# Adaptive FFN kernel: reordered PSUM ring tiles and ScalarE steps, with the shared-LoRA low-half work moved to GpSimd

A Trainium2 kernel in raw Bass, reviewed for correctness before it was run.

## The reference

~~~python
import numpy as np
import jax
import jax.numpy as jnp
def _softmax(x, axis=-1):
    return jax.nn.softmax(x, axis=axis)
def _gelu(x):
    return jax.nn.gelu(x, approximate=True)
def _silu(x):
    return jax.nn.silu(x)
def _sigmoid(x):
    return jax.nn.sigmoid(x)
def _layernorm(x, axis=-1, eps=1e-05):
    m = jnp.mean(x, axis=axis, keepdims=True)
    v = jnp.var(x, axis=axis, keepdims=True)
    return (x - m) / jnp.sqrt(v + eps)
def _scatter_add(tgt, idx, src, axis=0):
    return tgt.at[idx].add(src)
def _segment_sum(src, seg, n):
    return jax.ops.segment_sum(src, seg, n)
kernel_name = 'mk_adaln_ffn_d2_seqx_r8_9b0f8c'
def setup_inputs(seed: int=0):
    np.random.seed(seed)
    _w = jnp.asarray
    def _rec_inputs():
        import jax
        import jax.numpy as jnp
        _rk = jax.random.key(seed)
        x = -0.000125 + 0.9999 * jax.random.normal(jax.random.fold_in(_rk, 1), (64, 32, 512), jnp.float32)
        _lenS = 32 - jax.random.randint(jax.random.fold_in(_rk, 7), (64,), 0, max(1, 32 // 4) + 1, jnp.int32)
        _lenS2 = 32 - jax.random.randint(jax.random.fold_in(_rk, 8), (64,), 0, max(1, 32 // 4) + 1, jnp.int32)
        cond_128 = 0.0061147 + 1.02565 * jax.random.normal(jax.random.fold_in(_rk, 11), (64, 128), jnp.float32)
        fside_S_0 = -0.022604 + 0.987366 * jax.random.normal(jax.random.fold_in(_rk, 12), (32,), jnp.float32)
        return (x, cond_128, fside_S_0)
    x, cond_128, fside_S_0 = _rec_inputs()
    def _L0_cond_setup():
        import jax, jax.numpy as jnp
        import numpy as np
        K = 8
        T = 1.0
        D_EMBD = 128
        IN_C = 32
        OUT_C = 32
        BS = 32
        H = 512
        HID = 128
        key = jax.random.key(seed)
        ks = jax.random.split(key, 10)
        s = lambda fan_in: 1.0 / np.sqrt(fan_in)
        return {'x': jax.random.normal(ks[0], (BS, IN_C, H), dtype=jnp.float32), 'embedding': jax.random.normal(ks[1], (BS, D_EMBD), dtype=jnp.float32), 'W0': jax.random.normal(ks[2], (D_EMBD, HID), dtype=jnp.float32) * s(D_EMBD), 'b0': jnp.zeros((HID,), dtype=jnp.float32), 'W1': jax.random.normal(ks[3], (HID, HID), dtype=jnp.float32) * s(HID), 'b1': jnp.zeros((HID,), dtype=jnp.float32), 'W2': jax.random.normal(ks[4], (HID, K), dtype=jnp.float32) * s(HID), 'b2': jnp.zeros((K,), dtype=jnp.float32), 'weight': jax.random.normal(ks[5], (K, OUT_C, IN_C, 1), dtype=jnp.float32) * s(IN_C), 'bias_k': jax.random.normal(ks[6], (K, OUT_C), dtype=jnp.float32) * 0.1}
    _L0_cond_all = _L0_cond_setup()
    _L0_cond_in = {k: v for k, v in _L0_cond_all.items() if k in ('W0', 'b0', 'W1', 'b1', 'W2', 'b2', 'weight', 'bias_k')}
    del _L0_cond_all
    def _L0_ffn_setup():
        import jax, jax.numpy as jnp
        import numpy as np
        GROUP_SIZE = 128
        def dequantize(imatrix, scales, zeros, group_size, out_dtype):
            rs = jnp.repeat(scales, group_size, axis=0)
            rz = jnp.repeat(zeros, group_size, axis=0)
            return ((imatrix.astype(rs.dtype) - rz.astype(rs.dtype)) * rs).astype(out_dtype)
        key = jax.random.key(seed)
        ks = jax.random.split(key, 10)
        H, I, G = (512, 1792, GROUP_SIZE)
        B, S = (4, 256)
        x = jax.random.normal(ks[0], (B, S, H), dtype=jnp.float32)
        gate_w = jax.random.randint(ks[1], (H, I), 0, 16, dtype=jnp.int32)
        gate_z = jax.random.randint(ks[2], (H // G, I), 0, 16, dtype=jnp.int32)
        gate_s = jax.random.uniform(ks[3], (H // G, I), dtype=jnp.float32) * 0.01
        up_w = jax.random.randint(ks[4], (H, I), 0, 16, dtype=jnp.int32)
        up_z = jax.random.randint(ks[5], (H // G, I), 0, 16, dtype=jnp.int32)
        up_s = jax.random.uniform(ks[6], (H // G, I), dtype=jnp.float32) * 0.01
        down_w = jax.random.randint(ks[7], (I, H), 0, 16, dtype=jnp.int32)
        down_z = jax.random.randint(ks[8], (I // G, H), 0, 16, dtype=jnp.int32)
        down_s = jax.random.uniform(ks[9], (I // G, H), dtype=jnp.float32) * 0.01
        return {'x': x, 'gate_w': gate_w, 'gate_z': gate_z, 'gate_s': gate_s, 'up_w': up_w, 'up_z': up_z, 'up_s': up_s, 'down_w': down_w, 'down_z': down_z, 'down_s': down_s}
    _L0_ffn_all = _L0_ffn_setup()
    _L0_ffn_in = {k: v for k, v in _L0_ffn_all.items() if k in ('gate_w', 'gate_z', 'gate_s', 'up_w', 'up_z', 'up_s', 'down_w', 'down_z', 'down_s')}
    del _L0_ffn_all
    def _L1_cond_setup():
        import jax, jax.numpy as jnp
        import numpy as np
        from jax import lax
        N, C_IN, L = (32, 32, 512)
        C_OUT, K, GROUPS = (32, 9, 4)
        C_DIM, PAD, STRIDE = (128, 4, 1)
        key = jax.random.key(seed)
        k1, k2, k3, k4, k5 = jax.random.split(key, 5)
        x = jax.random.normal(k1, (N, C_IN, L), dtype=jnp.float32)
        c = jax.random.normal(k2, (N, C_DIM), dtype=jnp.float32)
        weight = jax.random.normal(k3, (C_OUT, C_IN // GROUPS, K), dtype=jnp.float32)
        c_weight = jax.random.normal(k4, (C_OUT, C_DIM), dtype=jnp.float32)
        bias = jax.random.normal(k5, (C_OUT,), dtype=jnp.float32)
        return {'x': x, 'c': c, 'weight': weight, 'c_weight': c_weight, 'bias': bias}
    _L1_cond_all = _L1_cond_setup()
    _L1_cond_in = {k: v for k, v in _L1_cond_all.items() if k in ('weight', 'c_weight')}
    del _L1_cond_all
    def _L1_ffn_setup():
        import jax, jax.numpy as jnp
        import numpy as np
        B, T, D_IN, D_OUT = (8, 256, 512, 512)
        N_LORAS, RANK = (16, 32)
        SCALING = 1.0
        key = jax.random.key(seed)
        ks = jax.random.split(key, 8)
        std = 1.0 / D_IN ** 0.5
        x = jax.random.normal(ks[0], (B, T, D_IN), dtype=jnp.float32)
        idx = jax.random.randint(ks[1], (B,), 0, N_LORAS)
        gate = jax.nn.one_hot(idx, N_LORAS, dtype=jnp.float32)
        kernel = jax.random.normal(ks[2], (D_IN, D_OUT), dtype=jnp.float32) * std
        bias = jnp.zeros((D_OUT,), dtype=jnp.float32)
        lora_A = jax.random.normal(ks[3], (N_LORAS, RANK, D_IN), dtype=jnp.float32) * std
        lora_B = jax.random.normal(ks[4], (N_LORAS, D_OUT, RANK), dtype=jnp.float32) * 0.01
        lora_A_shared = jax.random.normal(ks[5], (RANK, D_IN), dtype=jnp.float32) * std
        lora_B_shared = jax.random.normal(ks[6], (D_OUT, RANK), dtype=jnp.float32) * 0.01
        return {'x': x, 'gate': gate, 'kernel': kernel, 'bias': bias, 'lora_A': lora_A, 'lora_B': lora_B, 'lora_A_shared': lora_A_shared, 'lora_B_shared': lora_B_shared}
    _L1_ffn_all = _L1_ffn_setup()
    _L1_ffn_in = {k: v for k, v in _L1_ffn_all.items() if k in ('gate', 'kernel', 'bias', 'lora_A', 'lora_B', 'lora_A_shared', 'lora_B_shared')}
    del _L1_ffn_all
    return {'x': x, 'cond_128': cond_128, 'fside_S_0': fside_S_0, 'L0_cond_W0': _L0_cond_in['W0'], 'L0_cond_b0': _L0_cond_in['b0'], 'L0_cond_W1': _L0_cond_in['W1'], 'L0_cond_b1': _L0_cond_in['b1'], 'L0_cond_W2': _L0_cond_in['W2'], 'L0_cond_b2': _L0_cond_in['b2'], 'L0_cond_weight': _L0_cond_in['weight'], 'L0_cond_bias_k': _L0_cond_in['bias_k'], 'L0_ffn_gate_w': _L0_ffn_in['gate_w'], 'L0_ffn_gate_z': _L0_ffn_in['gate_z'], 'L0_ffn_gate_s': _L0_ffn_in['gate_s'], 'L0_ffn_up_w': _L0_ffn_in['up_w'], 'L0_ffn_up_z': _L0_ffn_in['up_z'], 'L0_ffn_up_s': _L0_ffn_in['up_s'], 'L0_ffn_down_w': _L0_ffn_in['down_w'], 'L0_ffn_down_z': _L0_ffn_in['down_z'], 'L0_ffn_down_s': _L0_ffn_in['down_s'], 'L1_cond_weight': _L1_cond_in['weight'], 'L1_cond_c_weight': _L1_cond_in['c_weight'], 'L1_ffn_gate': _L1_ffn_in['gate'], 'L1_ffn_kernel': _L1_ffn_in['kernel'], 'L1_ffn_bias': _L1_ffn_in['bias'], 'L1_ffn_lora_A': _L1_ffn_in['lora_A'], 'L1_ffn_lora_B': _L1_ffn_in['lora_B'], 'L1_ffn_lora_A_shared': _L1_ffn_in['lora_A_shared'], 'L1_ffn_lora_B_shared': _L1_ffn_in['lora_B_shared']}
def reference(x, cond_128, fside_S_0, L0_cond_W0, L0_cond_b0, L0_cond_W1, L0_cond_b1, L0_cond_W2, L0_cond_b2, L0_cond_weight, L0_cond_bias_k, L0_ffn_gate_w, L0_ffn_gate_z, L0_ffn_gate_s, L0_ffn_up_w, L0_ffn_up_z, L0_ffn_up_s, L0_ffn_down_w, L0_ffn_down_z, L0_ffn_down_s, L1_cond_weight, L1_cond_c_weight, L1_ffn_gate, L1_ffn_kernel, L1_ffn_bias, L1_ffn_lora_A, L1_ffn_lora_B, L1_ffn_lora_A_shared, L1_ffn_lora_B_shared):
    import jax
    import jax.numpy as jnp
    def _L0_cond_ref(x, embedding, W0, b0, W1, b1, W2, b2, weight, bias_k):
        import jax, jax.numpy as jnp
        import numpy as np
        K = 8
        T = 1.0
        D_EMBD = 128
        IN_C = 32
        OUT_C = 32
        BS = 32
        H = 512
        HID = 128
        h = jax.nn.gelu(embedding @ W0 + b0, approximate=False)
        h = jax.nn.gelu(h @ W1 + b1, approximate=False)
        att = jax.nn.softmax((h @ W2 + b2) / T, axis=-1)
        agg_w = jnp.einsum('bk,koi->boi', att, weight[..., 0])
        agg_b = att @ bias_k
        out = jnp.einsum('boi,bih->boh', agg_w, x) + agg_b[:, :, None]
        return out
    def _L0_ffn_ref(x, gate_w, gate_z, gate_s, up_w, up_z, up_s, down_w, down_z, down_s):
        import jax, jax.numpy as jnp
        import numpy as np
        GROUP_SIZE = 128
        def dequantize(imatrix, scales, zeros, group_size, out_dtype):
            rs = jnp.repeat(scales, group_size, axis=0)
            rz = jnp.repeat(zeros, group_size, axis=0)
            return ((imatrix.astype(rs.dtype) - rz.astype(rs.dtype)) * rs).astype(out_dtype)
        dt = x.dtype
        gate_proj = dequantize(gate_w, gate_s, gate_z, GROUP_SIZE, dt)
        up_proj = dequantize(up_w, up_s, up_z, GROUP_SIZE, dt)
        down_proj = dequantize(down_w, down_s, down_z, GROUP_SIZE, dt)
        gate = jax.nn.silu(jnp.dot(x, gate_proj))
        up = jnp.dot(x, up_proj)
        return jnp.dot(gate * up, down_proj)
    def _L1_cond_ref(x, c, weight, c_weight, bias):
        import jax, jax.numpy as jnp
        import numpy as np
        from jax import lax
        N, C_IN, L = (32, 32, 512)
        C_OUT, K, GROUPS = (32, 9, 4)
        C_DIM, PAD, STRIDE = (128, 4, 1)
        out = lax.conv_general_dilated(x, weight, window_strides=(STRIDE,), padding=[(PAD, PAD)], dimension_numbers=('NCH', 'OIH', 'NCH'), feature_group_count=GROUPS)
        ctx = jnp.einsum('nd,od->no', c, c_weight)
        out = out + ctx[:, :, None] + bias[None, :, None]
        return out
    def _L1_ffn_ref(x, gate, kernel, bias, lora_A, lora_B, lora_A_shared, lora_B_shared):
        import jax, jax.numpy as jnp
        import numpy as np
        B, T, D_IN, D_OUT = (8, 256, 512, 512)
        N_LORAS, RANK = (16, 32)
        SCALING = 1.0
        base_out = jnp.matmul(x, kernel) + bias
        b = gate.shape[0]
        x_flat = x.reshape(b, -1, x.shape[-1])
        A_eff = jnp.einsum('bn,nri->bri', gate, lora_A)
        B_eff = jnp.einsum('bn,nor->bor', gate, lora_B)
        Ax = jnp.einsum('bri,bti->btr', A_eff, x_flat)
        delta_flat = jnp.einsum('bor,btr->bto', B_eff, Ax)
        Ax_s = jnp.einsum('ri,bti->btr', lora_A_shared, x_flat)
        delta_flat = delta_flat + jnp.einsum('or,btr->bto', lora_B_shared, Ax_s)
        delta = delta_flat.reshape(x.shape[:-1] + (kernel.shape[-1],))
        return base_out + (SCALING * delta).astype(base_out.dtype)
    x = x + _L0_ffn_ref(_L0_cond_ref(x, cond_128, L0_cond_W0, L0_cond_b0, L0_cond_W1, L0_cond_b1, L0_cond_W2, L0_cond_b2, L0_cond_weight, L0_cond_bias_k), L0_ffn_gate_w, L0_ffn_gate_z, L0_ffn_gate_s, L0_ffn_up_w, L0_ffn_up_z, L0_ffn_up_s, L0_ffn_down_w, L0_ffn_down_z, L0_ffn_down_s)
    x = x + _L1_ffn_ref(_L1_cond_ref(x, cond_128, L1_cond_weight, L1_cond_c_weight, fside_S_0), L1_ffn_gate, L1_ffn_kernel, L1_ffn_bias, L1_ffn_lora_A, L1_ffn_lora_B, L1_ffn_lora_A_shared, L1_ffn_lora_B_shared)
    return x
_drawn_inputs = setup_inputs
def setup_inputs(seed=0):
    import zlib
    import numpy as np
    out = dict(_drawn_inputs(seed))
    spreads = {'L0_cond_b0': (0.0, 0.8),
     'L0_cond_b1': (0.0, 0.8),
     'L0_cond_b2': (0.0, 0.746),
     'L1_ffn_bias': (0.0, 0.8)}
    factors = {}
    for name, (base, spread) in spreads.items():
        noise = np.random.default_rng([zlib.crc32(name.encode()), seed]).standard_normal(out[name].shape)
        drawn = base * np.exp(spread * noise) if base else spread * noise
        out[name] = jnp.asarray(drawn.astype(out[name].dtype))
    for name, factor in factors.items():
        out[name] = (out[name] * factor).astype(out[name].dtype)
    return out
~~~

## The kernel before

This version passed the check below.

Parts that the change does not touch are left out, as marked.

~~~python
from contextlib import ExitStack
import concourse.bass as bass
from concourse import mybir
F32 = mybir.dt.float32
F32R = mybir.dt.float32r
I32 = mybir.dt.int32
ALU = mybir.AluOpType
ACT = mybir.ActivationFunctionType
AX = mybir.AxisListType
P = 128
B, S, H = 64, 32, 512
I = 1792
G = H // P
IT = I // P
TOK = 512
TB = B * S // TOK
BB = TOK // S
UNITS = TB * IT
PH = 4
C = H // P
KX = 8
NL, R = 16, 32
GB = 8
QB = 4
NQ = B // QB
BANKS = 8
LAG = 2
HBUF = LAG + 1
SLOTS = 4
AHEAD = 4
AGG_AT = (1, 3, 5)
MIX_AT = 8
WOVEN = {UNITS - 2: 2, UNITS - 1: 3, UNITS: 3}
LORA_A_AT, LORA_B_AT = (1, 2), (3, 4)
START = dict(w0=128, emb=B, b0=1, w1=128, b1=1, w2=KX, b2=KX, cw=128, fside=1)
CONV_W = 3 * P
KEEP = dict(ident=128, delta=32, wmix=2 * 32, gate=4 * GB, sgu=IT * 2 * G, sd=C * IT, bias=C, bk=32, sha=PH * R)
def spans(widths):
    at, out = 0, {}
    for name, w in widths.items():
        out[name] = (at, at + w)
        at += w
    return out, at
START_AT, START_W = spans(START)
KEEP_AT, KEEP_W = spans(KEEP)
def second_layer():
    out = []
    def add(engine, *tile):
        out.append((tile, engine))
    add("dve", "turn", 0)
    for q in range(NQ + 5):
        if q + 1 < NQ:
            add("dve", "turn", q + 1)
        if q < NQ:
            add("dve", "conv", q)
        if 1 <= q <= NQ:
            add("dve", "back", q - 1)
        if q in LORA_A_AT:
            for k in range(2):
                add("dve", "lora_a", 2 * LORA_A_AT.index(q) + k)
        if q in LORA_B_AT:
            add("dve", "lora_b", LORA_B_AT.index(q))
        if q >= 4 and q % 4 == 0 and q // 4 <= TB:
            add("dve", "ax", q // 4 - 1)
        if q >= 5 and (q - 5) // 4 < TB:
            add("dve", "lin", (q - 5) // 4, (q - 5) % 4)
    return out
def ring_order():
    out = []
    def add(engine, *tile):
        out.append((tile, engine))
    def zero(it, kind):
        add("act" if kind == 2 else "dve", "zero", it, kind)
    start_codes = [(it, kind) for it in range(AHEAD) for kind in range(3)]
    def codes(n):
        for _ in range(min(n, len(start_codes))):
            zero(*start_codes.pop(0))
    add("act", "hid", 0)
    add("act", "hid", 1)
    add("act", "logit")
    add("dve", "ctx")
    codes(2)
    add("dve", "att")
    codes(4)
    add("act", "agg", 0)
    codes(3)
    for c in range(G):
        add("dve", "mix", 0, c)
        codes(1)
    codes(3 * AHEAD)
    second = second_layer()
    for u in range(UNITS + LAG):
        tb, it = divmod(u, IT)
        for g in range(G):
            prep = u + AHEAD < IT
            if u < UNITS:
                add("act" if g == 0 else "dve", "gate", u, g)
                if g == 2 and tb + 1 < TB and MIX_AT < it <= MIX_AT + G:
                    add("dve", "mix", tb + 1, it - MIX_AT - 1)
                if g == 1 and prep:
                    zero(u + AHEAD, 0)
                add("act" if g == 0 else "dve", "up", u, g)
                if g in (1, 2) and prep:
                    zero(u + AHEAD, g)
            if u >= LAG:
                add("act", "down", u - LAG, g)
            if g == 0 and u in AGG_AT:
                add("act", "agg", AGG_AT.index(u) + 1)
        out += [second.pop(0) for _ in range(WOVEN.get(u, 0))]
    return out + second
def ffn_block_kernel(nc, start, keep, conv, codes, zeros, x_rows, x_phase, k_raw, lora_a, lora_b, shared_b, out):
    ring = ring_order()
    place = {tile: n for n, (tile, _) in enumerate(ring)}
    turns = {"act": 0, "dve": 0}
    freed_at = []
    for _, engine in ring:
        turns[engine] += 1
        freed_at.append((engine, turns[engine]))
    with ExitStack() as ctx:
        def sb(name, shape, dt=F32):
            return ctx.enter_context(nc.sbuf_tensor(name, shape, dt))
        def sem(name):
            return ctx.enter_context(nc.semaphore(name))
        psum = ctx.enter_context(nc.psum_tensor("psum", [P, BANKS, 512], F32))
# ... lines 125 to 127 left out
        hid = sb("hid", [P, HBUF, 2, TOK], F32R)
        resid = sb("resid", [P, B, PH, S])
        acc = sb("acc", [P, 2, 2, TOK])
        part = sb("part", [P, 3, TOK])
        blocks = sb("blocks", [P, BB // 4, P])
        load = sb("load", [P, 5120])
        agg = sb("agg", [P, TB * 4, S])
        abr = sb("abr", [64, TOK], F32R)
        convw = sb("convw", [P, 2, 3 * P], F32R)
# ... lines 137 to 144 left out
        silu_warm = sb("silu_warm", [1, 1])
        def kept(name, rows=P):
            a, b = KEEP_AT[name]
            return kc[0:rows, a:b]
        wgu_v = wgu[:, :].rearrange("p (t k g i) -> p t k g i", t=IT, k=2, g=G)
        wd_v = wd[:, :].rearrange("p (t c m) -> p t c m", t=IT, c=C)
        mixed_v = mixed[:, :, :, :].rearrange("p b h (g t) -> p b h g t", g=G)
        sgu = kept("sgu").rearrange("p (t k g) -> p t k g", t=IT, k=2)
        sd = kept("sd").rearrange("p (c t) -> p c t", c=C)
        ident = kept("ident")
        acc_f = acc[:, :, :, :].rearrange("p a b t -> p (a b t)")
        def first(name, rows=P):
# ... lines 157 to 166 left out
        chooser = load[:, 4096:5120].rearrange("p (k n) -> p k n", k=2)
        conv_f = agg[:, 4:16, :].rearrange("p n o -> p (n o)")
        k_f = load[:, 0:2048]
        la_f = load[:, 2048:4096].rearrange("p (k n) -> p k n", k=4)
        lb_f = la_f
        shb_f = acc_f[64:96, 0:512]
        cin = wgu[:, 0:2080].rearrange("p (s h b m) -> p s h b m", s=2, h=2, b=QB)
        kr = wgu[:, 2080:6176].rearrange("p (h k c m) -> p h k c m", h=2, k=PH, c=C)
        ar = wgu[:, 6176:9248].rearrange("p (h k t r) -> p h k t r", h=2, k=PH, t=TB)
        br = wgu[0:96, 9248:13344].rearrange("p (h t c m) -> p h t c m", h=2, t=TB, c=C)
        cout = load[:, 4096:5120].rearrange("p (s b m) -> p s b m", s=2, b=QB)
        gsel_two = (agg[:, :, :].rearrange("p (k b) r -> p k (b r)", k=2),
                    blocks[:, :, :].rearrange("p (k b) r -> p k (b r)", k=2))
        def gsel(n):
            return gsel_two[n // 2][:, n % 2, :]
        lin_in = mixed[:, :, :, :].rearrange("p s h (b k o) -> p s h b k o", b=BB, k=PH)
        axr = hid[0:96, :, :, :]
        staged = part
# ... lines 185 to 206 left out
        added = sem("added")
        k_hi, k_lo = sem("k_hi"), sem("k_lo")
        pads = sem("pads")
        ax_pads = sem("ax_pads")
        turn_hi, back_hi, la_hi, lb_hi, ax_hi = (sem("turn_hi"), sem("back_hi"), sem("la_hi"),
                                                 sem("lb_hi"), sem("ax_hi"))
        sh_hi, sh_lo = sem("sh_hi"), sem("sh_lo")
        gsel_ready = sem("gsel_ready")
        def bank(*tile):
# ... lines 216 to 221 left out
        def choose(eng, tb):
            if tb:
                is_filled(eng, "agg", tb - 1)
            for k in range(2):
                a = attrep[:, k, tb * BB:(tb + 1) * BB].unsqueeze(2).to_broadcast([P, BB, S])
                d = kept("delta").unsqueeze(1).to_broadcast([P, BB, S])
                last = eng.tensor_tensor(chooser[:, k, :].rearrange("p (b i) -> p b i", b=BB), a, d, ALU.mult)
            last.then_inc(chooser_ready, 1)
        def bias(eng, tb):
            if tb == 1:
                is_filled(eng, "agg", TB - 1)
            if tb > 1:
                eng.wait_ge(ab_lo, tb)
            a = att_t[:, tb * BB:(tb + 1) * BB].unsqueeze(2).to_broadcast([KX, BB, S])
            b = kept("bk", KX).unsqueeze(1).to_broadcast([KX, BB, S])
            eng.tensor_tensor(abf(tb).rearrange("k (b o) -> k b o", b=BB), a, b, ALU.mult)\
               .then_inc(abf_ready, 1)
        def bias_lo(eng, tb):
            eng.wait_ge(ab_hi, tb + 1)
            eng.tensor_tensor(abr[32:32 + KX, :], abf(tb), abr[0:KX, :], ALU.subtract)\
               .then_inc(ab_lo, 1)
        rest = [tile for tile, _ in second_layer()]
# ... lines 244 to 246 left out
        def _(sp):
            def load_codes(it):
                for n in range(3 * it, 3 * it + 3):
                    if n >= SLOTS:
# ... lines 251 to 253 left out
                        else:
                            is_freed(sp, "zero", last_it, last_kind)
                    sp.dma_start(stage[:, n % SLOTS, :].bitcast(I32), codes[n]).then_inc(codes_in[n % SLOTS], 16)
            def load_rows(tb):
                if tb:
# ... lines 259 to 280 left out
            sp.wait_ge(hid_lo, UNITS)
            sp.dma_start(shb_f, shared_b).then_inc(shb_in, 16)
            is_filled(sp, "lora_a", PH - 1)
            sp.dma_start(lb_f, lora_b).then_inc(lb_in, 16)
            for n in range(TB * C):
                tb, c = divmod(n, C)
                is_freed(sp, "lin", tb, c)
                sp.dma_start(out[tb, c], staged[:, n % 3, :]).then_inc(stored[n % 3], 16)
            for s in range(3):
                sp.wait_ge(stored[s], 16 * len(range(s, TB * C, 3)))
        @block.tensor
        def _(pe):
# ... lines 293 to 307 left out
            def aggregate(tb):
                t = claim("agg", tb)
                pe.wait_ge(chooser_ready, tb + 1)
                for n in range(4):
                    for k in range(2):
                        last = pe.matmul(t[:, n * S:(n + 1) * S], chooser[:, k, n * P:(n + 1) * P],
                                         kept("wmix").rearrange("p (k o) -> p k o", k=2)[:, k, :],
                                         start=(k == 0), stop=(k == 1))
                last.then_inc(filled, 1)
# ... lines 317 to 329 left out
            def project(u, kind, g):
                tb, it = divmod(u, IT)
                t = claim(("gate", "up")[kind], u, g)
                if it == 0 and kind == 0:
                    is_freed(pe, "mix", tb, g)
                if tb == 0 and g == 0:
                    is_freed(pe, "zero", it, kind)
                for half in range(2):
# ... lines 338 to 394 left out
            THREE = ((0, 0), (0, 1), (1, 0))
            def lora_down(tb):
                t = claim("ax", tb)
                is_freed(pe, "back", 4 * tb + 3)
                if tb == 0:
                    is_freed(pe, "lora_a", PH - 1)
                    pe.wait_ge(sh_lo, 1)
                n = 0
                for k in range(PH):
                    for w, x in THREE:
                        last = pe.matmul(t[0:96, :], ar[:, w, k, tb, :], lin_in[:, tb % 2, x, :, k, :],
                                         start=(n == 0), stop=(n == 11))
                        n += 1
                last.then_inc(filled, 1)
            def linear(tb, c):
                t = claim("lin", tb, c)
                if tb == 0 and c == 0:
                    pe.wait_ge(k_lo, 1)
                    is_freed(pe, "lora_b", 1)
                    pe.wait_ge(sh_lo, 2)
                n = 0
                for k in range(PH):
                    for w, x in THREE:
                        pe.matmul(t, kr[:, w, k, c, :], lin_in[:, tb % 2, x, :, k, :],
# ... lines 419 to 422 left out
                for n, (w, x) in enumerate(THREE):
                    last = pe.matmul(t, br[:, w, tb, c, :], axr[:, tb % 2, x, :], start=False, stop=(n == 2))
                last.then_inc(filled, 1)
            for (kind, *at), _ in ring:
                if kind == "hid" and at[0] == 0:
                    pe.wait_ge(start_in, 16)
                    pe.matmul(claim("hid", 0)[:, 0:B], first("w0"), first("emb"),
# ... lines 430 to 451 left out
                elif kind == "zero":
                    if at == [0, 0]:
                        pe.wait_ge(zeros_ready, 1)
                    spread_zeros(*at)
                elif kind == "agg":
                    aggregate(*at)
                elif kind == "mix":
# ... lines 459 to 475 left out
                elif kind == "ax":
                    lora_down(*at)
                elif kind == "lin":
                    linear(*at)
        @block.scalar
        def _(act):
# ... lines 482 to 520 left out
            def keep_down(it):
                is_filled(act, "zero", it, 2)
                act.activation(wd_v[:, it, :, :].rearrange("p a b -> p (a b)"), bank("zero", it, 2),
                               ACT.Copy).then_inc(freed["act"], 1)
            def keep_blocks(tb):
                is_filled(act, "agg", tb)
                if tb == 1:
                    act.wait_ge(conv_lo, 1)
                act.activation(agg[:, 4 * tb:4 * tb + 4, :],
                               bank("agg", tb)[:, 0:4 * S].rearrange("p (n o) -> p n o", n=4), ACT.Copy)\
                   .then_inc(freed["act"], 1)
            def place_blocks(tb):
                is_freed(act, "agg", tb)
                if tb:
                    act.wait_ge(filled, place[("mix", tb - 1, G - 1)] + 1)
                for j in range(4):
                    r = slice(S * j, S * j + S)
                    last = act.activation(blocks[r, :, r], agg[r, 4 * tb:4 * tb + 4, :], ACT.Copy)
                last.then_inc(blocks_ready, 1)
            def turned_hi(q):
                is_filled(act, "turn", q)
                if q == 0:
                    act.wait_ge(pads, 1)
                act.activation(cin[:, q % 2, 0, :, 1:1 + P],
                               bank("turn", q).rearrange("p (b m) -> p b m", b=QB), ACT.Copy)\
                   .then_inc(turn_hi, 1)
            def back_in_hi(q):
                is_filled(act, "back", q)
                act.activation(lin_in[:, (q // 4) % 2, 0, (q % 4) * QB:(q % 4 + 1) * QB, :, :],
                               bank("back", q).rearrange("p (b k o) -> p b k o", b=QB, k=PH), ACT.Copy)\
                   .then_inc(back_hi, 1)
            def second_layer_tile(kind, *at):
                if kind == "turn":
                    turned_hi(*at)
                    if at[0] == 2:
                        act.wait_ge(k_in, 16)
                        act.activation(kr[:, 0].rearrange("p k c m -> p (k c m)"), k_f, ACT.Copy)\
                           .then_inc(k_hi, 1)
                    if at[0] == 3:
                        for h in range(TB):
                            last = act.activation(ar[:, 0, :, h, 64:96],
                                                  kept("sha").rearrange("p (k r) -> p k r", k=PH), ACT.Copy)
                        last.then_inc(sh_hi, 1)
                    if at[0] == 4:
                        act.wait_ge(shb_in, 16)
                        for h in range(TB):
                            last = act.activation(br[64:96, 0, h, :, :].rearrange("p c m -> p (c m)"),
                                                  shb_f, ACT.Copy)
                        last.then_inc(sh_hi, 1)
                elif kind == "back":
                    back_in_hi(*at)
                elif kind == "lora_a":
                    is_filled(act, "lora_a", at[0])
                    act.activation(ar[:, 0, at[0], :, 0:64],
                                   bank("lora_a", at[0])[:, 0:GB * R].rearrange("p (t r) -> p t r", t=TB),
                                   ACT.Copy).then_inc(la_hi, 1)
                elif kind == "lora_b":
                    is_filled(act, "lora_b", at[0])
                    for h in range(2):
                        last = act.activation(
                            br[0:64, 0, 2 * at[0] + h, :, :].rearrange("p c m -> p (c m)"),
                            bank("lora_b", at[0])[64 * h:64 * h + 64, :], ACT.Copy)
                    last.then_inc(lb_hi, 1)
                elif kind == "ax":
                    tb = at[0]
                    is_filled(act, "ax", tb)
                    t = bank("ax", tb)
                    act.wait_ge(ax_pads, 2)
                    act.activation(axr[0:32, tb % 2, 0, 0:256], t[0:32, 0:256], ACT.Copy)
                    act.activation(axr[32:64, tb % 2, 0, 256:512], t[32:64, 256:512], ACT.Copy)
                    act.activation(axr[64:96, tb % 2, 0, :], t[64:96, :], ACT.Copy).then_inc(ax_hi, 1)
            for (kind, *at), _ in ring[:place["gate", 0, 0]]:
# ... lines 593 to 596 left out
                elif kind == "logit":
                    act.wait_ge(warm, 1)
                    act.activation(soft[0:1, 3:4], ones[0:1, 0:1], ACT.Exp).then_inc(warm, 1)
                    act.wait_ge(negmax_ready, 1)
                    act.activation(soft[:, 4:4 + KX], bank("logit")[0:B, 0:KX], ACT.Exp, bias=soft[:, 1:2],
                                   accum_out=soft[:, 2:3]).then_inc(freed["act"], 1)
                    act.activation(silu_warm[:, :], ones[0:1, 0:1], ACT.Silu)
                elif kind == "zero" and at[1] == 1:
                    down_to_float(at[0])
                elif kind == "zero" and at[1] == 2:
                    keep_down(at[0])
                elif kind == "att":
                    bias_hi(0)
                elif kind == "agg":
                    keep_blocks(0)
                    place_blocks(0)
                elif kind == "mix":
                    mixed_hi(0, at[1])
            act.wait_ge(conv_in, 16)
            act.activation(convw[:, 0, :], conv_f, ACT.Copy).then_inc(conv_hi, 1)
            for u in range(UNITS + 1):
                tb, it = divmod(u, IT)
                if u < UNITS:
                    first_group(u, 0)
                if 1 <= u <= UNITS:
                    silu(u - 1)
                if u < UNITS:
                    first_group(u, 1)
                if u >= LAG:
                    scale_down(u - LAG, 0)
                if u + AHEAD < IT:
                    down_to_float(u + AHEAD)
                if 1 <= u <= UNITS:
                    product_hi(u - 1)
                if u in AGG_AT:
                    keep_blocks(AGG_AT.index(u) + 1)
                if tb + 1 < TB and MIX_AT < it <= MIX_AT + G:
                    mixed_hi(tb + 1, it - MIX_AT - 1)
                for c in range(1, C):
                    if c == 2 and u + AHEAD < IT:
                        keep_down(u + AHEAD)
                    if u >= LAG:
                        scale_down(u - LAG, c)
                if tb + 1 < TB and it == MIX_AT:
                    place_blocks(tb + 1)
                if tb + 1 < TB and it == MIX_AT - 1:
                    bias_hi(tb + 1)
                for tile in woven.get(u, ()):
                    second_layer_tile(*tile)
            for c in range(C):
                scale_down(UNITS - 1, c)
            for tile in rest:
                second_layer_tile(*tile)
        @block.gpsimd
        def _(pool):
            pool.memset(ones[:, :], 1.0).then_inc(memsets, 1)
            pool.memset(onesr[:, :].bitcast(F32), 1.0).then_inc(memsets, 1)
            pool.memset(abr[:, :].bitcast(F32), 0.0).then_inc(memsets, 1)
            pool.memset(blocks[:, :, :], 0.0).then_inc(memsets, 1)
            is_freed(pool, "att")
            pool.wait_ge(keep_in, 16)
            for (kind, *at), _ in ring:
                if kind == "agg" and at[0] + 1 < TB:
                    choose(pool, at[0] + 1)
                elif kind == "gate" and at[1] == 0:
                    tb, it = divmod(at[0], IT)
                    if tb + 1 < TB and it == MIX_AT - 2:
                        pool.wait_ge(added, (at[0] - LAG) * C)
                        bias(pool, tb + 1)
                        pool.wait_ge(abf_ready, tb + 2)
                    if tb + 1 < TB and it == MIX_AT:
                        pool.wait_ge(added, (at[0] - LAG) * C)
                        bias_lo(pool, tb + 1)
                        pool.wait_ge(ab_lo, tb + 2)
                elif kind == "down":
                    u, c = at
                    tb = u // IT
                    if u % IT == 0 and c == 0:
                        pool.wait_ge(resid_in[tb], 16)
                    is_freed(pool, "down", u, c)
                    if u:
                        pool.wait_ge(added, (u - 1) * C + c + 1)
                    slot = (u * C + c) % 3
                    r = resid[:, tb * BB:(tb + 1) * BB, c, :]
                    pool.tensor_tensor(r, r, part[:, slot, :].rearrange("p (b o) -> p b o", b=BB),
                                       ALU.add).then_inc(added, 1)
            pool.wait_ge(added, UNITS * C)
            pool.memset(axr[0:32, :, :, 256:512].bitcast(F32), 0.0).then_inc(ax_pads, 1)
            pool.wait_ge(ax_pads, 1)
            pool.memset(axr[32:64, :, :, 0:256].bitcast(F32), 0.0).then_inc(ax_pads, 1)
            pool.wait_ge(ax_pads, 2)
            pool.wait_ge(k_hi, 1)
            pool.tensor_tensor(kr[:, 1].rearrange("p k c m -> p (k c m)"), k_f,
                               kr[:, 0].rearrange("p k c m -> p (k c m)"), ALU.subtract).then_inc(k_lo, 1)
        @block.vector
        def _(dve):
            steps = [0]
            def chain(ins):
                steps[0] += 1
                ins.then_inc(dve_chain, 1)
                dve.wait_ge(dve_chain, steps[0])
            def split_codes(it, kind):
                is_filled(dve, "zero", it, kind)
                n = 3 * it + kind
                dve.wait_ge(codes_in[n % SLOTS], 16 * (n // SLOTS + 1))
                if it == IT - 1 and kind == 1:
                    is_filled(dve, "zero", IT - 1, 2)
                dve.tensor_tensor(wgu_v[:, it, kind, :, :].rearrange("p a b -> p (a b)"),
                                  stage[:, n % SLOTS, :].bitcast(I32),
                                  bank("zero", it, kind), ALU.add).then_inc(freed["dve"], 1)
            def mixed_lo(tb, c):
                dve.wait_ge(mix_hi, tb * G + c + 1)
                dve.tensor_tensor(mixed_v[:, tb % 2, 1, c, :], bank("mix", tb, c),
                                  mixed_v[:, tb % 2, 0, c, :], ALU.subtract).then_inc(freed["dve"], 1)
            def add_group(u, kind, g):
                name = ("gate", "up")[kind]
                is_filled(dve, name, u, g)
                is_freed(dve, name, u, g - 1)
                a = acc[:, u % 2, kind, :]
                dve.scalar_tensor_tensor(a, bank(name, u, g), sgu[:, u % IT, kind, g:g + 1], a,
                                         ALU.mult, ALU.add).then_inc(freed["dve"], 1)
            def product(u):
                dve.wait_ge(silu_done, u + 1)
                is_freed(dve, "up", u, G - 1)
                dve.tensor_tensor(acc[:, u % 2, 1, :], acc[:, u % 2, 0, :], acc[:, u % 2, 1, :],
                                  ALU.mult).then_inc(prod_done, 1)
            def product_lo(u):
                dve.wait_ge(hid_hi, u + 1)
                dve.tensor_tensor(hid[:, u % HBUF, 1, :], acc[:, u % 2, 1, :], hid[:, u % HBUF, 0, :],
                                  ALU.subtract).then_inc(hid_lo, 1)
            def select_gates():
                for half in range(2):
                    last = dve.tensor_tensor(
                        gsel_two[half].rearrange("p k (b r) -> p (k b) r", r=R),
                        kept("gate")[:, 2 * GB * half:2 * GB * (half + 1)].unsqueeze(2).to_broadcast([P, 2 * GB, R]),
                        kept("delta").unsqueeze(1).to_broadcast([P, 2 * GB, R]), ALU.mult)
                last.then_inc(gsel_ready, 1)
            def second_layer_tile(kind, *at):
                if kind == "turn":
                    q = at[0]
                    if q == 1:
                        select_gates()
                    dve.wait_ge(turn_hi, q + 1)
                    dve.tensor_tensor(cin[:, q % 2, 1, :, 1:1 + P],
                                      bank("turn", q).rearrange("p (b m) -> p b m", b=QB),
                                      cin[:, q % 2, 0, :, 1:1 + P], ALU.subtract).then_inc(freed["dve"], 1)
                    if q == 3:
                        dve.wait_ge(sh_hi, 1)
                        for h in range(TB):
                            last = dve.tensor_tensor(ar[:, 1, :, h, 64:96],
                                                     kept("sha").rearrange("p (k r) -> p k r", k=PH),
                                                     ar[:, 0, :, h, 64:96], ALU.subtract)
                        last.then_inc(sh_lo, 1)
                    if q == 4:
                        dve.wait_ge(sh_hi, 2)
                        for h in range(TB):
                            last = dve.tensor_tensor(br[64:96, 1, h, :, :].rearrange("p c m -> p (c m)"),
                                                     shb_f,
                                                     br[64:96, 0, h, :, :].rearrange("p c m -> p (c m)"),
                                                     ALU.subtract)
                        last.then_inc(sh_lo, 1)
                elif kind == "conv":
                    q = at[0]
                    is_filled(dve, "conv", q)
                    dve.tensor_tensor(cout[:, q % 2, :, :],
                                      bank("conv", q).rearrange("p (b m) -> p b m", b=QB),
                                      ctxb[:, q * QB:(q + 1) * QB].unsqueeze(2).to_broadcast([P, QB, P]),
                                      ALU.add).then_inc(freed["dve"], 1)
                elif kind == "back":
                    q = at[0]
                    dve.wait_ge(back_hi, q + 1)
                    rows = slice((q % 4) * QB, (q % 4 + 1) * QB)
                    dve.tensor_tensor(lin_in[:, (q // 4) % 2, 1, rows, :, :],
                                      bank("back", q).rearrange("p (b k o) -> p b k o", b=QB, k=PH),
                                      lin_in[:, (q // 4) % 2, 0, rows, :, :], ALU.subtract)\
                       .then_inc(freed["dve"], 1)
                elif kind == "lora_a":
                    k = at[0]
                    dve.wait_ge(la_hi, k + 1)
                    dve.tensor_tensor(ar[:, 1, k, :, 0:64],
                                      bank("lora_a", k)[:, 0:GB * R].rearrange("p (t r) -> p t r", t=TB),
                                      ar[:, 0, k, :, 0:64], ALU.subtract).then_inc(freed["dve"], 1)
                elif kind == "lora_b":
                    dve.wait_ge(lb_hi, at[0] + 1)
                    for h in range(2):
                        tb = 2 * at[0] + h
                        last = dve.tensor_tensor(br[0:64, 1, tb, :, :].rearrange("p c m -> p (c m)"),
                                                 bank("lora_b", at[0])[64 * h:64 * h + 64, :],
                                                 br[0:64, 0, tb, :, :].rearrange("p c m -> p (c m)"),
                                                 ALU.subtract)
                    last.then_inc(freed["dve"], 1)
                elif kind == "ax":
                    tb = at[0]
                    dve.wait_ge(ax_hi, tb + 1)
                    t = bank("ax", tb)
                    for rows, cols in ((slice(0, 32), slice(0, 256)), (slice(32, 64), slice(256, 512)),
                                       (slice(64, 96), slice(0, 512))):
                        last = dve.tensor_tensor(axr[rows, tb % 2, 1, cols], t[rows, cols],
                                                 axr[rows, tb % 2, 0, cols], ALU.subtract)
                    last.then_inc(freed["dve"], 1)
                elif kind == "lin":
                    tb, c = at
                    n = tb * C + c
                    is_filled(dve, "lin", tb, c)
                    if n < 3:
                        dve.wait_ge(added, UNITS * C)
                    else:
                        dve.wait_ge(stored[n % 3], 16 * (n // 3))
                    dve.scalar_tensor_tensor(staged[:, n % 3, :].rearrange("p (b o) -> p b o", b=BB),
                                             bank("lin", tb, c).rearrange("p (b o) -> p b o", b=BB),
                                             kept("bias")[:, c:c + 1],
                                             resid[:, tb * BB:(tb + 1) * BB, c, :],
                                             ALU.add, ALU.add).then_inc(freed["dve"], 1)
            dve.wait_ge(zeros_in, 16)
            dve.tensor_scalar(zeros_r, zeros_i, -1.0, None, ALU.mult)
            dve.wait_ge(keep_in, 16)
            dve.tensor_copy(identr[:, :], ident).then_inc(zeros_ready, 1)
            for (kind, *at), _ in ring[:place["gate", 0, 0]]:
                if kind == "zero" and at[1] < 2:
                    split_codes(*at)
                elif kind == "logit":
# ... lines 818 to 820 left out
                elif kind == "ctx":
                    is_filled(dve, "ctx")
                    dve.tensor_scalar(ctxb[:, :], bank("ctx")[:, 0:B], first("fside"), None, ALU.add)\
                       .then_inc(freed["dve"], 1)
                elif kind == "att":
# ... lines 826 to 835 left out
                    bias(dve, 0)
                elif kind == "agg":
                    dve.wait_ge(memsets, 3)
                    bias_lo(dve, 0)
                elif kind == "mix":
                    mixed_lo(0, at[1])
            dve.wait_ge(conv_hi, 1)
            dve.tensor_tensor(convw[:, 1, :], conv_f, convw[:, 0, :], ALU.subtract).then_inc(conv_lo, 1)
            for u in range(UNITS + 1):
                tb, it = divmod(u, IT)
# ... lines 846 to 857 left out
                if u >= 1:
                    product_lo(u - 1)
                if tb + 1 < TB and MIX_AT < it <= MIX_AT + G:
                    mixed_lo(tb + 1, it - MIX_AT - 1)
                if u < UNITS:
# ... lines 863 to 872 left out
def lay_out(d):
# ... lines 874 to 879 left out
    x = d["x"]
    conv = np.zeros((3, PH, S, PH, S), np.float32)
    w = d["L1_cond_weight"]
    for j in range(3):
        for p in range(PH):
            for p2 in range(PH):
                tap = 4 * (j - 1) + p - p2 + 4
                if 0 <= tap <= 8:
# ... lines 888 to 890 left out
    start = dict(
        w0=d["L0_cond_W0"], w1=d["L0_cond_W1"], w2=d["L0_cond_W2"], emb=d["cond_128"].T,
        cw=np.tile(d["L1_cond_c_weight"].T, (1, PH)), b0=d["L0_cond_b0"][:, None], b1=d["L0_cond_b1"][:, None],
        fside=np.tile(d["fside_S_0"], PH)[:, None], b2=d["L0_cond_b2"][None, :])
    sgu = np.stack([d["L0_ffn_gate_s"], d["L0_ffn_up_s"]])
    keep = dict(
        ident=np.eye(P, dtype=np.float32), delta=np.tile(np.eye(S, dtype=np.float32), (P // S, 1)),
# ... lines 898 to 901 left out
        bias=d["L1_ffn_bias"].reshape(P, C), bk=d["L0_cond_bias_k"],
        sha=d["L1_ffn_lora_A_shared"].T.reshape(P, PH, R))
    keep["wmix"] = keep["wmix"].reshape(P, 2 * S)
    guw = np.stack([d["L0_ffn_gate_w"], d["L0_ffn_up_w"]]).reshape(2, G, P, IT, P).transpose(3, 2, 0, 1, 4)
    dw = phase_cols(d["L0_ffn_down_w"]).reshape(IT, P, 1, C, P)
    codes = np.concatenate([guw, dw], axis=2).reshape(IT, P, 3, 512).transpose(0, 2, 1, 3).reshape(3 * IT, P, 512)
    guz = np.stack([d["L0_ffn_gate_z"], d["L0_ffn_up_z"]]).reshape(2, G, IT, P).transpose(0, 2, 1, 3)
    zeros = np.concatenate([guz.reshape(2 * IT, 512), phase_cols(d["L0_ffn_down_z"]).reshape(IT, 512)])
    k = phase_cols(d["L1_ffn_kernel"]).reshape(P, PH * C * P)
    la = d["L1_ffn_lora_A"].reshape(4, 4 * R, P, PH).transpose(1, 0, 3, 2)
    lb = phase_cols(d["L1_ffn_lora_B"].transpose(0, 2, 1)).reshape(4, 4 * R, H).transpose(1, 0, 2)
    shb = phase_cols(d["L1_ffn_lora_B_shared"].T).reshape(R, H)
    arrays = dict(
        start=np.concatenate([padded(start[n]) for n in START], axis=1),
        keep=np.concatenate([padded(keep[n]) for n in KEEP], axis=1),
        conv=conv.reshape(3, P, P).transpose(1, 0, 2).reshape(P, CONV_W), codes=codes, zeros=zeros, x_rows=x.reshape(TB, 4, P, H).transpose(0, 2, 1, 3),
        x_phase=x.reshape(B, S, P, PH).transpose(2, 0, 3, 1), k_raw=k, lora_a=la.reshape(P, 4, H),
        lora_b=lb, shared_b=shb)
    return {n: np.ascontiguousarray(a) for n, a in arrays.items()}
def kernel(**inputs):
# ... lines 922 to 926 left out
    args = [nc.dram_tensor(n, a.shape, mybir.dt.from_np(a.dtype), kind="ExternalInput").ap()
            for n, a in arrays.items()]
    out = nc.dram_tensor("out", (TB, C, P, TOK), F32, kind="ExternalOutput").ap()
# ... lines 930 to 934 left out
~~~

## The change

The change aims to shorten stalls by reordering independent work. In the PSUM ring the first aggregation tile comes one code tile earlier, and each `lin` tile is issued ahead of the next block's `ax`, so TensorE has work while the `back` halves settle. ScalarE drains the aggregation bank before the hidden-product rounding, and it rounds the small shared LoRA A before the large kernel matrix. The low halves of the shared LoRA A and B move from VectorE to GpSimd, which is nearly idle in the second layer.

~~~diff
--- before.py
+++ after.py
@@ -59,12 +59,12 @@
             for k in range(2):
                 add("dve", "lora_a", 2 * LORA_A_AT.index(q) + k)
         if q in LORA_B_AT:
             add("dve", "lora_b", LORA_B_AT.index(q))
+        if q >= 5 and (q - 5) // 4 < TB:
+            add("dve", "lin", (q - 5) // 4, (q - 5) % 4)
         if q >= 4 and q % 4 == 0 and q // 4 <= TB:
             add("dve", "ax", q // 4 - 1)
-        if q >= 5 and (q - 5) // 4 < TB:
-            add("dve", "lin", (q - 5) // 4, (q - 5) % 4)
     return out
 def ring_order():
     out = []
     def add(engine, *tile):
@@ -80,11 +80,11 @@
     add("act", "logit")
     add("dve", "ctx")
     codes(2)
     add("dve", "att")
+    codes(3)
+    add("act", "agg", 0)
     codes(4)
-    add("act", "agg", 0)
-    codes(3)
     for c in range(G):
         add("dve", "mix", 0, c)
         codes(1)
     codes(3 * AHEAD)
@@ -551,13 +551,13 @@
                    .then_inc(back_hi, 1)
             def second_layer_tile(kind, *at):
                 if kind == "turn":
                     turned_hi(*at)
-                    if at[0] == 2:
+                    if at[0] == 3:
                         act.wait_ge(k_in, 16)
                         act.activation(kr[:, 0].rearrange("p k c m -> p (k c m)"), k_f, ACT.Copy)\
                            .then_inc(k_hi, 1)
-                    if at[0] == 3:
+                    if at[0] == 2:
                         for h in range(TB):
                             last = act.activation(ar[:, 0, :, h, 64:96],
                                                   kept("sha").rearrange("p (k r) -> p k r", k=PH), ACT.Copy)
                         last.then_inc(sh_hi, 1)
@@ -625,12 +625,12 @@
                 if u >= LAG:
                     scale_down(u - LAG, 0)
                 if u + AHEAD < IT:
                     down_to_float(u + AHEAD)
+                if u in AGG_AT:
+                    keep_blocks(AGG_AT.index(u) + 1)
                 if 1 <= u <= UNITS:
                     product_hi(u - 1)
-                if u in AGG_AT:
-                    keep_blocks(AGG_AT.index(u) + 1)
                 if tb + 1 < TB and MIX_AT < it <= MIX_AT + G:
                     mixed_hi(tb + 1, it - MIX_AT - 1)
                 for c in range(1, C):
                     if c == 2 and u + AHEAD < IT:
@@ -684,11 +684,22 @@
             pool.memset(axr[0:32, :, :, 256:512].bitcast(F32), 0.0).then_inc(ax_pads, 1)
             pool.wait_ge(ax_pads, 1)
             pool.memset(axr[32:64, :, :, 0:256].bitcast(F32), 0.0).then_inc(ax_pads, 1)
             pool.wait_ge(ax_pads, 2)
+            pool.wait_ge(sh_hi, 1)
+            for h in range(TB):
+                last = pool.tensor_tensor(ar[:, 1, :, h, 64:96], kept("sha").rearrange("p (k r) -> p k r", k=PH),
+                                          ar[:, 0, :, h, 64:96], ALU.subtract)
+            last.then_inc(sh_lo, 1)
             pool.wait_ge(k_hi, 1)
             pool.tensor_tensor(kr[:, 1].rearrange("p k c m -> p (k c m)"), k_f,
                                kr[:, 0].rearrange("p k c m -> p (k c m)"), ALU.subtract).then_inc(k_lo, 1)
+            pool.wait_ge(sh_hi, 2)
+            pool.wait_ge(k_lo, 1)
+            for h in range(TB):
+                last = pool.tensor_tensor(br[64:96, 1, h, :, :].rearrange("p c m -> p (c m)"), shb_f,
+                                          br[64:96, 0, h, :, :].rearrange("p c m -> p (c m)"), ALU.subtract)
+            last.then_inc(sh_lo, 1)
         @block.vector
         def _(dve):
             steps = [0]
             def chain(ins):
@@ -739,23 +750,8 @@
                     dve.wait_ge(turn_hi, q + 1)
                     dve.tensor_tensor(cin[:, q % 2, 1, :, 1:1 + P],
                                       bank("turn", q).rearrange("p (b m) -> p b m", b=QB),
                                       cin[:, q % 2, 0, :, 1:1 + P], ALU.subtract).then_inc(freed["dve"], 1)
-                    if q == 3:
-                        dve.wait_ge(sh_hi, 1)
-                        for h in range(TB):
-                            last = dve.tensor_tensor(ar[:, 1, :, h, 64:96],
-                                                     kept("sha").rearrange("p (k r) -> p k r", k=PH),
-                                                     ar[:, 0, :, h, 64:96], ALU.subtract)
-                        last.then_inc(sh_lo, 1)
-                    if q == 4:
-                        dve.wait_ge(sh_hi, 2)
-                        for h in range(TB):
-                            last = dve.tensor_tensor(br[64:96, 1, h, :, :].rearrange("p c m -> p (c m)"),
-                                                     shb_f,
-                                                     br[64:96, 0, h, :, :].rearrange("p c m -> p (c m)"),
-                                                     ALU.subtract)
-                        last.then_inc(sh_lo, 1)
                 elif kind == "conv":
                     q = at[0]
                     is_filled(dve, "conv", q)
                     dve.tensor_tensor(cout[:, q % 2, :, :],
~~~

## The check

The check is the build for the chip, then a run in the instruction-level simulator with its race detector on. The run must end, and the outputs must be finite and agree with the reference within bounds. The ways it can end:

A. it passes
B. a data race: two accesses to the same memory (SBUF, PSUM or DRAM) that nothing orders, a PSUM bank conflict among them
C. a semaphore race: a wait that different increments can meet, or an increment or clear that is not ordered with a wait and can change what the wait sees
D. deadlock or hang: instructions wait on each other for ever, whether the build finds the cycle, the simulator stops, or the run times out
E. NaN or inf turns up in an output or on the way
F. wrong values: finite, but they differ from the reference by more than the check allows
G. a read of memory that was never written or still holds another tile's data, or an access out of bounds
H. the build refuses the kernel: no space, an operand or instruction that the hardware rules do not allow, or a check of the builder such as low-precision accumulation
I. the chip stops the program with an error

## The review, before the run

**Moved subtractions (`sh_hi`, `sh_lo`, `k_hi`, `k_lo`).** This is the riskiest area.
- ScalarE raises `sh_hi` to 1 at turn 2 and to 2 at turn 4. GpSimd waits for 1, then 2, in that order.
- GpSimd raises `sh_lo` once after the four `ar` subtractions and once after the four `br` ones. The VectorE increments are deleted, so the total stays 2. TensorE waits `sh_lo` 1 in `lora_down(0)` and 2 in `linear(0, 0)`.
- Only the last of each four carries the increment. `choose` on GpSimd already does this, and the start-up `memsets` count also relies on in-order completion there.
- No new GpSimd instruction reads what GpSimd wrote just before. The Trainium skill's GPSIMD page warns about that case. Inputs come from ScalarE (`ar[:, 0]`, `br[.., 0]`) and from DMAs. `shb_in` reaches GpSimd through `sh_hi`, and GpSimd waited on `keep_in` itself.

**Cycle through GpSimd.**
- Its new waits need ScalarE turns 2, 3 and 4. Those need no `sh_lo` or `k_lo`; TensorE first needs `sh_lo` at `ax 0`, in loop step q=4 after turn 5.
- `ax_pads` reaches 2 before the new waits, so ScalarE's `ax` step is not held.
- `shb_in` follows `hid_lo >= UNITS`, which VectorE reaches at u=56. No cycle.

**Aliasing in `wgu`.**
- Each `it` takes 1024 columns. `ar` covers 6176:9248, that is `it` 6 to 9, last read at u=51. `br` ends in `it` 13, last read at u=55.
- Turn 2 sits in the ring after every projection of u=55. `is_filled(act, "turn", 2)` therefore covers the earlier `ar` write, and `sh_hi` carries that order to GpSimd.
- `ar[:, 1, :, h, 64:96]` and VectorE's `ar[:, 1, k, :, 0:64]` interleave but share no byte. The earlier version already had unordered interleaved accesses of this kind in `ar[:, 0]`.
- `br[64:96]` and `br[0:64]` are disjoint partitions.

**`k_hi` at turn 3.** It has one increment and one visible wait, on GpSimd. `k_f` is still guarded by `k_in`. TensorE still waits `k_lo` before `linear`.

**Start of the ring.**
- The old order is z(1,2) at 10 and agg 0 at 11; the new order swaps them. No later tile shifts.
- Both are freed by ScalarE, whose prologue walks the same ring, so freed counts match.
- agg 0 now reuses `logit`'s bank and z(1,2) reuses `ctx`'s. `claim` takes its counts from the ring.
- agg 0 needs the chooser from VectorE's `att` step, not z(1,2). z(1,2) still precedes `down_to_float(2)`.

**`keep_blocks` before `product_hi`.**
- `product_hi` is not in the ring's freed count. The ScalarE frees remain gate 0, up 0, down 0, agg, then down 1, the zero tile and the later downs.
- At u=1, agg 1's bank waits on zero(4,1), freed during VectorE's u=0 work. It does not need `product_hi(0)`.
- At u=3 and u=5, TensorE needs `hid` of u-2, which is already finished. Choosers 2 and 3 need at most down(1,0), freed by `scale_down` at u=3 ahead of `keep_blocks`.

**`lin` before `ax`.**
- The order differs only at q=8, 12 and 16: lin(0,3)/ax 1, lin(1,3)/ax 2, lin(2,3)/ax 3. Both are VectorE-freed, and all engines walk the same list.
- ax tb overwrites `axr[tb % 2]`. Its last reader, lin(tb-2,3), is at q=4tb, while ax tb is at q=4tb+4.
- back 8 overwrites `lin_in[0]` at q=9, after lin(0,3) at q=8.
- The first eight woven tiles do not change.

**Shapes and types.** `sha` and the `ar` slices are both [128, 4, 32]. `shb_f` and `br` both start at partition 64 with 32 rows and 512 columns. GpSimd already wrote the same kind of `wgu` view for `kr`. The arithmetic is the same subtraction.

**Least trust:** the new GpSimd tail, because its three waits follow ScalarE's turn order and two TensorE tiles hang on it. Some helper bodies are not shown.

Chances: A 91%, B 3%, C 1.5%, D 2%, E 0.3%, F 0.7%, G 0.5%, H 0.8%, I 0.2%.

Forecast: A

## The result

The version passed the check.

## Which parts matter

Each of these was run through the same check:

- the change without its part at lines 63 to 66 (from `if q >= 4 and q % 4 == 0 and q // 4 <= TB:`) of the kernel before: passed the check
- the change without its part at lines 688 to 688 (from `pool.wait_ge(k_hi, 1)`) of the kernel before: deadlocked ("DeadlockException: Deadlock detected! / simulate(): machine quiescent with 41 timeline(s) still parked — deadlock: /   core 0 I-154: parked on SemWait { wait: SyncWait { sync_type: semaphore, id: 122, ant_name: Some("freed_dve"), wait_mode: sem_ge_imm, wait_value: Some(408), wait_reg: None }, receive_overhead_ns: 0 }")
- the change without its part at lines 691 to 757 (from `@block.vector`) of the kernel before: failed with a data race ("RaceCondition: Single-core race (core 0) / WRITE(wgu) without proper synchronization with prior op WRITE(wgu) which is DVE instruction #519, but this WRITE is only synchronized with DVE instructions through #514. / Prior Instruction I-6983 : DVE TensorTensor wait:S[sh_hi]>=1 out=[dt.float32r@wgu_set+7776:[[14336, 128], [384, 4], [1, 32]]] in=[dt.float32@kc_set+460:[[588, 128], [1, 128]], dt.float32r@wgu_set+6240:[[14336, 128], [384, 4], [1, 32]]] op=AluOpType.subtract ")

## Why

The full change passed. The reduced runs show which edits depend on each other.

**The count of `sh_lo`.** VectorE used to make both increments, and GpSimd now makes both. It makes one after four `ar[:, 1, :, h, 64:96]` subtractions and one after four `br[64:96, 1, h, :, :]` subtractions. TensorE waits for 1 in `lora_down(0)` and for 2 in `linear(0, 0)`.

GpSimd runs the `ar` block before the `br` block. The value 1 therefore means that the shared A is ready, and 2 that both are.

The run without the part at line 688 shows the margin. There VectorE's copies are gone and GpSimd does only `br` of the two blocks, so `sh_lo` stops at 1. In code order:
- TensorE reaches `ax 0`, whose wait for 1 is met by the `br` increment. That is the wrong increment, since the low half of the shared A was not computed.
- TensorE then reaches `lin(0, 0)` and parks at `pe.wait_ge(sh_lo, 2)`, which nothing will raise.
- VectorE cannot get `lin(0, 0)` filled, and so cannot free it.
- The sync engine's `is_freed(sp, "lin", tb, c)` before the first store cannot be met.

The printed wait, `freed_dve` at 408, agrees. VectorE frees 28 `zero` tiles, `ctx`, `att`, 16 `mix` and 336 `gate`/`up` tiles, which is 382. In `second_layer`, steps q = 0 to 4 add 3 (with the leading `turn 0`), 5, 5, 4 and 5. At q = 5, `turn`, `conv` and `back` come before `lin(0, 0)`, so that tile is number 408. The engine of the parked instruction is not printed, so naming the sync engine is an inference.

**One writer for `ar[:, 1, .., 64:96]`.** The part at lines 691 to 757 holds both the new `br` block and the deletion on VectorE. Without it, VectorE still computes both subtractions while GpSimd also computes `ar`.

Both engines then wait for `sh_hi` before writing the same bytes, and neither waits for the other's subtraction. The reported write starts at `wgu_set+7776`, which is 6176 + 1536 + 64, or `ar[:, 1, :, 0, 64:96]`. The tool names VectorE's write as the prior one. Among the second-layer steps shown, the only other writer of those bytes is GpSimd's new block.

In the full change the slice has one writer in the second layer. VectorE's `lora_a` step writes columns 0:64 of each group of 96, so the two interleave without a shared byte. The detector accepted that in the full run.

**Reuse of `wgu`.** GpSimd reaches the new block only after `pool.wait_ge(added, UNITS * C)`, which follows every `down` tile. Projections that read this part of `wgu` come before the last of those tiles in TensorE's ring. `sh_hi` orders ScalarE's high halves before GpSimd reads them.

**Order of ScalarE's work.** `sh_hi` is raised at turn 2 and again at turn 4, and `k_hi` at turn 3. None of these steps waits on the new GpSimd work, so there is no cycle. Whether the swap of turns 2 and 3 is needed was not run.

**Ring edits.** Restoring `ax` before `lin` passed, so that reorder is not needed for correctness. TensorE's ring and the `rest` list that ScalarE walks both come from `second_layer`.

At the start, `agg 0` and `z(1,2)` exchange places 10 and 11. Both are freed by ScalarE, which follows the same ring. Moving `keep_blocks` ahead of `product_hi` keeps the order of ScalarE's frees. Neither edit was run alone or taken out; both are in the full change and in the first reduced run, which passed.

The evidence does not show any gain in time.

## On a chip

The simulator pass says nothing here about speed on a chip. The Trainium skill's GPSIMD Engine Reference puts a two-input elementwise operation at roughly half VectorE's rate, so whether the moved subtractions delay TensorE's `sh_lo` waits is open; no chip run is shown.

## The review in hindsight

The forecast was right. The deciding step was the count: "The VectorE increments are deleted, so the total stays 2", set against TensorE's waits for 1 and 2. The deadlock run confirms that the total cannot be smaller, since with one increment missing the kernel stops.

The check that "`ar[:, 1, :, h, 64:96]` and VectorE's `ar[:, 1, k, :, 0:64]` interleave but share no byte" was also the right one. The race run shows that the detector does report this region once two engines write the same slice.

The review named the GpSimd tail as the place of least trust, and both failing runs fall in that move. It gave the total of `sh_lo` but did not say outright that the `ar` block must come before the `br` block for the value 1 to mean the right thing. The code satisfies this, so the forecast was unaffected.

## What to carry to other kernels

When work moves from one engine to another, treat the added copy, the deleted copy and the semaphore total as one edit. In the runs here, a missing copy deadlocked and a leftover copy raced. Where one semaphore counts several different products, check the order of the producers as well as the total, because a wait for 1 is met by whichever increment comes first. Converting a parked wait value back into a tile by counting the frees is a quick way to find where a deadlock stands.
